# A change to a kernel

A Trainium2 kernel in Tile for eight cores. Each change is traced through the code before it is run; then its result is given, and at the end why.

## The inputs

From the reference program:

~~~python
kernel_name = 'mk_conv_seq_d1_conv_nchw512_372756'
_drawn_inputs = setup_float32
def setup_float32(seed: int = 0):
    np.random.seed(seed)
    _w = jnp.asarray
    def _rec_inputs():
        import jax
        import jax.numpy as jnp
        _gk = jax.random.key(0)
        x = 7.22e-05 + 1 * jax.random.normal(jax.random.fold_in(_gk, 1), (16, 512, 32, 32), jnp.float32)
        return x
    x = _rec_inputs()
    def _L0_conv_setup():
        import jax, jax.numpy as jnp
        import numpy as np
        NUM_GROUPS = 32
        EPS = 1e-06
        NUM_HEADS = 8
        def group_norm32(x, gamma, beta):
            b, c, h, w = x.shape
            xf = x.astype(jnp.float32).reshape(b, NUM_GROUPS, -1)
            mean = xf.mean(axis=-1, keepdims=True)
            var = xf.var(axis=-1, keepdims=True)
            xn = ((xf - mean) * jax.lax.rsqrt(var + EPS)).reshape(b, c, h, w)
            xn = xn * gamma[None, :, None, None] + beta[None, :, None, None]
            return xn.astype(x.dtype)
        key = jax.random.key(0)
        ks = jax.random.split(key, 4)
        b, c, h, w = (16, 512, 32, 32)
        x = jax.random.normal(ks[0], (b, c, h, w), dtype=jnp.float32)
        w_qkv = jax.random.normal(ks[1], (3 * c, c), dtype=jnp.float32) * (1.0 / np.sqrt(c))
        b_qkv = jnp.zeros((3 * c,), dtype=jnp.float32)
        w_proj = jax.random.normal(ks[2], (c, c), dtype=jnp.float32) * (1.0 / np.sqrt(c))
        b_proj = jnp.zeros((c,), dtype=jnp.float32)
        gamma = jnp.ones((c,), dtype=jnp.float32)
        beta = jnp.zeros((c,), dtype=jnp.float32)
        return {'x': x, 'w_qkv': w_qkv, 'b_qkv': b_qkv, 'w_proj': w_proj, 'b_proj': b_proj, 'gamma': gamma, 'beta': beta}
    _L0_conv_all = _L0_conv_setup()
    _L0_conv_in = {k: v for k, v in _L0_conv_all.items() if k in ('w_qkv', 'b_qkv', 'w_proj', 'b_proj', 'gamma', 'beta', )}
    del _L0_conv_all
    return {
        "x": x,
        "L0_conv_w_qkv": _L0_conv_in["w_qkv"],
        "L0_conv_b_qkv": _L0_conv_in["b_qkv"],
        "L0_conv_w_proj": _L0_conv_in["w_proj"],
        "L0_conv_b_proj": _L0_conv_in["b_proj"],
        "L0_conv_gamma": _L0_conv_in["gamma"],
        "L0_conv_beta": _L0_conv_in["beta"],
    }
def setup_float32(seed=0):
    import zlib
    import numpy as np
    out = dict(_drawn_inputs(seed))
    spreads = {'L0_conv_b_qkv': (0.0, 0.1),
     'L0_conv_b_proj': (0.0, 0.1),
     'L0_conv_gamma': (1.0, 0.2),
     'L0_conv_beta': (0.0, 0.1)}
    factors = {}
    for name, (base, spread) in spreads.items():
        noise = np.random.default_rng([zlib.crc32(name.encode()), seed]).standard_normal(out[name].shape)
        drawn = base * np.exp(spread * noise) if base else spread * noise
        out[name] = jnp.asarray(drawn.astype(out[name].dtype))
    for name, factor in factors.items():
        out[name] = (out[name] * factor).astype(out[name].dtype)
    return out
def setup_inputs():
    return {k: jnp.asarray(v).astype(jnp.bfloat16) for k, v in setup_float32(0).items()}
~~~

## The kernel

This version passes the check below.

~~~python
import concourse.bass as bass
import concourse.tile as tile
from concourse import mybir
from concourse.masks import make_identity
from concourse.libnrt import PhysicalAddress
from concourse.kernels.custom_comms.operand import get_peer_info
BF = mybir.dt.bfloat16
F32 = mybir.dt.float32
ACT = mybir.ActivationFunctionType
OP = mybir.AluOpType
ET = mybir.EngineType
L2P = {PhysicalAddress.from_phys(p).to_logical(): PhysicalAddress.from_phys(p) for p in range(128)}
NB = 2
NT = 4
HW = 1024
SCALE = 0.125
CYC = 3
RZ_LO = 1e-30
RZ_HI = 1e30
EPS = 1e-6
LAG1 = (14, 14, 14, 14, 14, 14, 13, 13, 12, 11, 10, 9, 8, 6, 4, 2)
SLICES = {0: [(0, 512), (512, 512)], 1: [(0, 512), (512, 256), (768, 256)]}
def input_shard_spec():
    return {"x": (("core_a", "core_b", "hbm"), None, None, None)}
class Step:
    __slots__ = ("b", "si", "n0", "ns", "pair", "ms", "unit")
class Unit:
    __slots__ = ("b", "si", "n0", "ns", "pair", "steps", "idx", "ptiles")
def build_units():
    units = []
    for b in range(NB):
        combos = []
        for si, (n0, ns) in enumerate(SLICES[b]):
            for pair in range(4):
                combos.append((si, n0, ns, pair))
        for si, n0, ns, pair in combos:
            u = Unit()
            u.b, u.si, u.n0, u.ns, u.pair, u.idx = b, si, n0, ns, pair, len(units)
            u.steps = []
            u.ptiles = {}
            units.append(u)
    steps = []
    for u in units:
        per = 512 // u.ns
        for m0 in range(0, 8, per):
            s = Step()
            s.b, s.si, s.n0, s.ns, s.pair, s.unit = u.b, u.si, u.n0, u.ns, u.pair, u
            s.ms = list(range(m0, m0 + per))
            u.steps.append(len(steps))
            steps.append(s)
    return units, steps
def kernel(tc, ins, outs):
    nc = tc.nc
    out = outs[0]
    x, wqkv, bqkv = ins["x"], ins["L0_conv_w_qkv"], ins["L0_conv_b_qkv"]
    wproj, bproj = ins["L0_conv_w_proj"], ins["L0_conv_b_proj"]
    gamma, beta = ins["L0_conv_gamma"], ins["L0_conv_beta"]
    units, steps = build_units()
    pieces = [(b, si, n0, ns) for b in range(NB) for si, (n0, ns) in enumerate(SLICES[b])]
    LAST = pieces[-1][:2]
    parts = [(p[0], p[1], p[3], c0, c1) for p in pieces for c0, c1 in ([(0, 2), (2, 4)] if p[0] == 1 else [(0, 4)])]
    SBLAND = [(1, 1), (1, 2)]
    NEAR = [(1, 2, 3), (4, 5, 6, 7)]
    land = {}
    for b, si, ns, c0, c1 in parts:
        for g in range(2):
            if (b, si) in SBLAND:
                continue
            land[b, si, c0, g] = nc.dram_tensor(f"land_{b}_{si}_{c0}_{g}", [len(NEAR[g]), (c1 - c0) * 128, ns], BF)
    redo = [nc.dram_tensor(f"redo_{b}", [8, 512, HW], BF) for b in range(NB)]
    from contextlib import ExitStack
    with ExitStack() as st:
        def pool(name, bufs=1, **kw):
            return st.enter_context(tc.tile_pool(name=name, bufs=bufs, **kw))
        const = pool("const")
        psS = pool("psS", 3, space=bass.MemoryType.PSUM)
        psM = pool("psM", 2, space=bass.MemoryType.PSUM)
        ppool = pool("ppool", 26)
        work = pool("work", 2)
        opool = pool("opool", 2)
        xs = [const.tile([128, NT, HW], BF, name=f"x{b}") for b in range(NB)]
        xn = [const.tile([128, NT, HW], BF, name=f"xn{b}") for b in range(NB)]
        wT = const.tile([128, NT, 1536], BF, name="wT")
        wpT = const.tile([128, NT, 512], BF, name="wpT")
        qk = [[const.tile([128, 2, HW], BF, name=f"qk{b}_{p}") for p in range(4)] for b in range(NB)]
        vv = [[const.tile([128, 8, 65], BF, name=f"v{b}_{m}") for m in range(8)] for b in range(NB)]
        ident = const.tile([128, 128], BF, name="ident")
        gmat = const.tile([128, 128], F32, name="gmat")
        par = const.tile([24, 128], BF, name="par")
        parT = const.tile([128, 24], F32, name="parT")
        bvb = const.tile([128, 512], BF, name="bvb")
        rzall = const.tile([128, 128], F32, name="rzall")
        def xsrc(b, t):
            return x[b, t * 128:(t + 1) * 128].rearrange("p h w -> p (h w)")
        for t in range(NT):
            nc.sync.dma_start(out=xs[0][:, t], in_=xsrc(0, t))
        nc.gpsimd.dma_start(out=par[0:4], in_=gamma.rearrange("(t p) -> t p", p=128))
        nc.gpsimd.dma_start(out=par[4:8], in_=beta.rearrange("(t p) -> t p", p=128))
        nc.gpsimd.dma_start(out=par[8:12], in_=bproj.rearrange("(t p) -> t p", p=128))
        nc.gpsimd.dma_start(out=par[12:24], in_=bqkv.rearrange("(t p) -> t p", p=128))
        for k in range(NT):
            nc.sync.dma_start(out=wT[:, k, 0:1024], in_=wqkv[0:1024, k * 128:(k + 1) * 128], transpose=True)
        for k in range(NT):
            nc.sync.dma_start(out=wT[:, k, 1024:1536], in_=wqkv[1024:1536, k * 128:(k + 1) * 128], transpose=True)
        for k in range(NT):
            nc.sync.dma_start(out=wpT[:, k, :], in_=wproj[:, k * 128:(k + 1) * 128], transpose=True)
        nc.sync.dma_start(out=bvb[:], in_=bqkv[1024:1536].rearrange("(a n) -> a n", a=1).to_broadcast([128, 512]))
        nc.sync.dma_start(out=xs[1][:], in_=x[1].rearrange("(t p) h w -> p t (h w)", p=128))
        st.enter_context(tc.manual_schedule(engines={ET.PE, ET.DVE, ET.Activation, ET.Pool}))
        make_identity(nc, ident[:])
        nc.gpsimd.memset(gmat[:], 1.0 / 16)
        nc.gpsimd.affine_select(out=gmat[:].rearrange("p (g j) -> p g j", j=16), in_=gmat[:].rearrange("p (g j) -> p g j", j=16),
                                pattern=[[-16, 8], [0, 16]], compare_op=OP.is_ge, fill=0.0, base=0, channel_multiplier=1)
        nc.gpsimd.affine_select(out=gmat[:].rearrange("p (g j) -> p g j", j=16), in_=gmat[:].rearrange("p (g j) -> p g j", j=16),
                                pattern=[[16, 8], [0, 16]], compare_op=OP.is_ge, fill=0.0, base=15, channel_multiplier=-1)
        for b in range(NB):
            for m in range(8):
                nc.gpsimd.memset(vv[b][m][:, :, 64:65], 1.0)
        def mm_tile(shape, dtype, name):
            return psM.tile(shape, dtype, name=name, tag="mm")
        wm = const.tile([128, 512], BF, name="wm")
        nc.vector.memset(wm[:], 0.0)
        epst = const.tile([128, 1], F32, name="epst")
        nc.vector.memset(epst[:], EPS)
        sq = const.tile([128, 1], F32, name="sq")
        nc.scalar.activation(sq[:], epst[:], ACT.Sqrt)
        def warm(n):
            wps = psS.tile([128, 2, 512], F32, name="wps", tag="s")
            for i in range(n):
                nc.tensor.matmul(wps[:, 0], wm[:, 0:128], wm[:], start=True, stop=True)
        warm(18)
        gT, bT, bpT, bqT = parT[:, 0:4], parT[:, 4:8], parT[:, 8:12], parT[:, 12:24]
        st2s = [const.tile([128, NT + 1, 2], F32, name=f"st2_{b}") for b in range(NB)]
        abt = [const.tile([128, 2, NT], F32, name=f"ab{b}") for b in range(NB)]
        def stat_tiles(b, halves):
            bss = {}
            for t, hs in halves:
                bss[t] = work.tile([128, 2, 6], F32, name=f"bs{t}")
                for h in hs:
                    nc.vector.bn_stats(bss[t][:, h], xs[b][:, t, h * 512:(h + 1) * 512])
            for t, hs in halves:
                nc.vector.bn_aggr(st2s[b][:, t], bss[t][:, 0:len(hs)].rearrange("p a f -> p (a f)"))
            for t, hs in halves:
                mt = st2s[b][:, t, 0:1]
                nc.vector.scalar_tensor_tensor(st2s[b][:, t, 1:2], mt, mt, st2s[b][:, t, 1:2], op0=OP.mult, op1=OP.add)
                if len(hs) == 1:
                    nc.vector.tensor_scalar(st2s[b][:, t], st2s[b][:, t], 0.5, None, op0=OP.mult)
        def stat_act(b, t, col, lo):
            junk = const.tile([128, HW], BF, name=f"junk{lo}", tag="junk")
            src = xs[b][:, t, lo:HW]
            nc.scalar.activation(junk[:, lo:HW], src, ACT.Identity, scale=1.0 / HW, accum_out=st2s[b][:, col, 0:1])
            nc.scalar.activation(junk[:, lo:HW], src, ACT.Square, scale=1.0 / 32, accum_out=st2s[b][:, col, 1:2])
        def stat_fin(b):
            st2 = st2s[b]
            gp = mm_tile([128, NT, 2], F32, "gp")
            nc.tensor.matmul(gp[:].rearrange("p t k -> p (t k)"), gmat[:], st2[:, 0:NT].rearrange("p t k -> p (t k)"), start=True, stop=(b == 1))
            if b == 0:
                nc.tensor.matmul(gp[:, NT - 1], gmat[:], st2[:, NT], start=False, stop=True)
            var = work.tile([128, NT], F32, name="var")
            gs = work.tile([128, NT, 2], F32, name="gs")
            nc.vector.tensor_copy(gs[:], gp[:])
            nc.vector.tensor_tensor(var[:], gs[:, :, 0], gs[:, :, 0], op=OP.mult)
            nc.vector.tensor_tensor(var[:], gs[:, :, 1], var[:], op=OP.subtract)
            rstd = work.tile([128, NT], F32, name="rstd")
            if b == 0:
                nc.vector.tensor_scalar(var[:], var[:], 0.0, None, op0=OP.max)
                nc.scalar.activation(rstd[:], var[:], ACT.Sqrt, bias=epst[:])
                ptp = mm_tile([128, 24], BF, "ptp")
                nc.tensor.transpose(ptp[:], par[:], ident[0:24, 0:24])
                nc.vector.tensor_copy(parT[:], ptp[:])
                warm(10)
                nc.vector.reciprocal(rstd[:], rstd[:])
            else:
                nc.vector.tensor_scalar(var[:], var[:], 0.0, EPS, op0=OP.max, op1=OP.add)
                ri = rstd[:].bitcast(mybir.dt.int32)
                nc.vector.tensor_scalar(ri, var[:].bitcast(mybir.dt.int32), 1, None, op0=OP.logical_shift_right)
                nc.vector.tensor_scalar(ri, ri, -1, 0x5F3759DF, op0=OP.mult, op1=OP.add)
                tmp = work.tile([128, NT], F32, name="tmp")
                for _ in range(3):
                    nc.gpsimd.tensor_tensor(tmp[:], rstd[:], rstd[:], op=OP.mult)
                    nc.gpsimd.tensor_tensor(tmp[:], tmp[:], var[:], op=OP.mult)
                    nc.gpsimd.tensor_scalar(tmp[:], tmp[:], -0.5, 1.5, op0=OP.mult, op1=OP.add)
                    nc.gpsimd.tensor_tensor(rstd[:], rstd[:], tmp[:], op=OP.mult)
            a, bb = abt[b][:, 0], abt[b][:, 1]
            eng = nc.vector if b == 0 else nc.gpsimd
            eng.tensor_tensor(a, rstd[:], gT, op=OP.mult)
            eng.tensor_tensor(bb, gs[:, :, 0], a, op=OP.mult)
            eng.tensor_tensor(bb, bT, bb, op=OP.subtract)
        def xnorm(b, t, h=None):
            a, bb = abt[b][:, 0], abt[b][:, 1]
            hs = slice(0, HW) if h is None else slice(h * 512, h * 512 + 512)
            if b == 0 and t == 1:
                nc.scalar.activation(xn[b][:, t, hs], xs[b][:, t, hs], ACT.Identity, bias=bb[:, t:t + 1], scale=a[:, t:t + 1])
            elif b == 0:
                nc.vector.tensor_scalar(xn[b][:, t, hs], xs[b][:, t, hs], a[:, t:t + 1], bb[:, t:t + 1], op0=OP.mult, op1=OP.add)
            else:
                nc.gpsimd.tensor_scalar(xn[b][:, t], xs[b][:, t], a[:, t:t + 1], bb[:, t:t + 1], op0=OP.mult, op1=OP.add)
        stat_act(0, 1, 1, 0)
        stat_act(0, 3, 4, 512)
        stat_tiles(0, [(0, (0, 1)), (2, (0, 1)), (3, (0,))])
        stat_fin(0)
        for h in range(2):
            for t in (0, 2, 3, 1):
                xnorm(0, t, h)
        KORD = (0, 2, 3, 1)
        def f_qk(b, pair, which, half):
            def go():
                ps = mm_tile([128, 512], F32, "qkps")
                ot = which * 4 + pair
                for k in KORD:
                    nc.tensor.matmul(ps[:], wT[:, k, ot * 128:(ot + 1) * 128], xn[b][:, k, half * 512:(half + 1) * 512],
                                     start=(k == KORD[0]), stop=(k == KORD[-1]))
                nc.vector.tensor_scalar(qk[b][pair][:, which, half * 512:(half + 1) * 512], ps[:], bqT[:, ot:ot + 1], None, op0=OP.add)
            return go
        def f_v(b, m):
            def go():
                ps = mm_tile([128, 512], F32, "vps")
                for k in range(NT):
                    nc.tensor.matmul(ps[:], xn[b][:, k, m * 128:(m + 1) * 128], wT[:, k, 1024:1536],
                                     start=(k == 0), stop=(k == NT - 1))
                nc.vector.tensor_tensor(vv[b][m][:, :, 0:64], ps[:].rearrange("p (h d) -> p h d", d=64),
                                        bvb[:].rearrange("p (h d) -> p h d", d=64), op=OP.add)
            return go
        o_tiles = {}
        oT_tiles = {}
        avs = {}
        zoff = [0]
        def f_av(u, es):
            nt = u.ns // 128
            ne = len(es)
            def go():
                av = mm_tile([128, 512], F32, "av")
                for q, e in enumerate(es):
                    for j in range(nt):
                        c = (q * nt + j) * 65
                        for m in range(8):
                            pt, off = u.ptiles[m]
                            nc.tensor.matmul(av[:, c:c + 65], pt[:, e, off + j * 128: off + (j + 1) * 128],
                                             vv[u.b][m][:, u.pair * 2 + e, :], start=(m == 0), stop=(m == 7))
                z0 = zoff[0]
                zoff[0] += ne * nt
                if es[0] == 0:
                    o_tiles[u.idx] = opool.tile([128, nt, 128], BF, name="o", tag="o")
                rz = rzall[:, z0:z0 + ne * nt].rearrange("p (e n a) -> p e n a", e=ne, a=1)
                avv = av[:, 0:ne * nt * 65].rearrange("p (e n d) -> p e n d", e=ne, d=65)
                nc.vector.reciprocal(rz, avv[:, :, :, 64:65])
                ov = o_tiles[u.idx][:, :, es[0] * 64:(es[-1] + 1) * 64].rearrange("p n (e d) -> p e n d", e=ne)
                nc.vector.tensor_tensor(ov, avv[:, :, :, 0:64], rz.to_broadcast([128, ne, nt, 64]), op=OP.mult)
            return go
        def f_tr(u):
            nt = u.ns // 128
            def go():
                key = (u.b, u.si)
                if key not in oT_tiles:
                    oT_tiles[key] = opool.tile([128, 4, u.ns], BF, name=f"oT{u.ns}", tag="oT")
                tp = mm_tile([128, u.ns], BF, "trps")
                for j in range(nt):
                    nc.tensor.transpose(tp[:, j * 128:(j + 1) * 128], o_tiles[u.idx][:, j], ident[:])
                nc.vector.tensor_copy(oT_tiles[key][:, u.pair], tp[:])
            return go
        y_tiles = {}
        def f_proj(b, si, n0, ns, ct):
            def go():
                key = (b, si)
                if ct == 0:
                    y_tiles[key] = opool.tile([128, NT, ns], BF, name=f"y{ns}", tag="y")
                ps = mm_tile([128, ns], F32, "pjps")
                for k in range(NT):
                    nc.tensor.matmul(ps[:], wpT[:, k, ct * 128:(ct + 1) * 128], oT_tiles[key][:, k], start=(k == 0), stop=(k == NT - 1))
                nc.vector.scalar_tensor_tensor(y_tiles[key][:, ct], ps[:], bpT[:, ct:ct + 1], xs[b][:, ct, n0:n0 + ns], op0=OP.add, op1=OP.add)
                if ct == NT - 1:
                    send(b, si, n0, ns, 2 * b, NT)
                elif b == 1 and ct == 1:
                    send(b, si, n0, ns, 0, 2)
            return go
        part_no = {(b, si, c0): i for i, (b, si, _, c0, _) in enumerate(parts)}
        for b, si, ns, c0, c1 in parts:
            for g in range(2):
                if (b, si) in SBLAND:
                    land[b, si, c0, g] = const.tile([128, len(NEAR[g]), c1 - c0, ns], BF, name=f"land_{b}_{si}_{c0}_{g}")
        flags = const.tile([1, 8, 16], F32, name="flags")
        cc = st.enter_context(tc.collective(replica_groups=[list(range(8))], shared_outs=[l[:] for l in land.values()] + [r[:] for r in redo] + [flags[:]],
                                            sems=2 * len(parts) + 1 + NB))
        first = [True]
        outr = out.rearrange("(q b) c h w -> b q c (h w)", b=NB)
        outv = out.rearrange("(q b) (t p) h w -> b p q t (h w)", b=NB, p=128)
        def send(b, si, n0, ns, c0, c1):
            recv = [cc.sems[2 * part_no[b, si, c0] + g] for g in range(2)]
            y = y_tiles[b, si]
            ld = [land[b, si, c0, g] for g in range(2)]
            for arm in tc.SwitchCoreId(engines=[ET.Pool, ET.SP], n=128):
                r = arm.logical % 8
                base = arm.logical - r
                if r != 0:
                    pi = get_peer_info(arm.pa, L2P[base])
                    g = 0 if r in NEAR[0] else 1
                    i = NEAR[g].index(r)
                    cc.remote_dma(ld[g][:, i] if (b, si) in SBLAND else ld[g][i].rearrange("(t p) n -> p t n", p=128), y[:, c0:c1], remote_sem=recv[g], pid=pi.peer_pid,
                                  routing_id=pi.peer_routing_id, dma_engine_mask=pi.peer_dma_mask)
                else:
                    if first[0]:
                        cc.wait_entry_barrier(synchronizes=[])
                    nc.sync.dma_start(out=outv[b][:, 0, c0:c1, n0:n0 + ns], in_=y[:, c0:c1])
                    for g in range(2):
                        tot = sum(bin(get_peer_info(L2P[base + q], arm.pa).peer_dma_mask).count("1") for q in NEAR[g])
                        cc.wait_inc(recv[g], tot, acquire=[ld[g][:]])
                        q0, q1 = NEAR[g][0], NEAR[g][-1] + 1
                        if (b, si) in SBLAND:
                            for ct in range(c0, c1):
                                nc.sync.dma_start(out=outv[b][:, q0:q1, ct, n0:n0 + ns], in_=ld[g][:, :, ct - c0])
                        else:
                            nc.sync.dma_start(out=outr[b][q0:q1, c0 * 128:c1 * 128, n0:n0 + ns], in_=ld[g][:])
            first[0] = False
        pre = []
        def last_pre(cts):
            b, si, n0, ns = pieces[-1]
            if LAST not in y_tiles:
                y_tiles[LAST] = opool.tile([128, NT, ns], BF, name="ylast", tag="y")
            for ct in cts:
                ps2 = mm_tile([128, 2, 256], F32, "pl") if ct == 2 else psS.tile([128, 2, 512], F32, name="pl", tag="s")
                pre.append(ps2[:, 0, 0:ns])
                nc.tensor.matmul(pre[ct], ident[:], xs[b][:, ct, n0:n0 + ns], start=True, stop=False)
                for k in range(3):
                    nc.tensor.matmul(pre[ct], wpT[:, k, ct * 128:(ct + 1) * 128], oT_tiles[LAST][:, k], start=False, stop=False)
        def last_fin():
            b, si, n0, ns = pieces[-1]
            y = y_tiles[LAST]
            for ct in range(NT):
                nc.tensor.matmul(pre[ct], wpT[:, 3, ct * 128:(ct + 1) * 128], oT_tiles[LAST][:, 3], start=False, stop=True)
                if ct % 2:
                    nc.scalar.activation(y[:, ct], pre[ct], ACT.Identity, bias=bpT[:, ct:ct + 1])
                    send(b, si, n0, ns, ct - 1, ct + 1)
                else:
                    nc.vector.tensor_scalar(y[:, ct], pre[ct], bpT[:, ct:ct + 1], None, op0=OP.add)
        MM = 0.263
        fill = []
        avq = []
        other = {}
        nsteps = len(steps)
        first_unit = {}
        for u in units:
            first_unit.setdefault((u.b, u.pair), u.steps[0])
        bstart = {0: 0, 1: min(u.steps[0] for u in units if u.b == 1)}
        vdone = [0, 0]
        def add(rel, dl, cost, fn, vb=None, rank=0):
            fill.append([rel, dl, len(fill), cost, fn, vb, rank])
        B1REL = 30
        half1 = {}
        for u in units:
            if u.n0 >= 512:
                half1.setdefault((u.b, u.pair), u.steps[0])
        for b in range(NB):
            for pair in range(4):
                st0 = first_unit[b, pair]
                for half in range(2):
                    for which in (1, 0):
                        if b == 0 and pair == 0 and half == 0:
                            continue
                        dl = half1[b, pair] - 3 if (half == 1 and which == 0) else st0 + 4 * half - 3
                        add(0 if b == 0 else B1REL, dl, 4 * MM, f_qk(b, pair, which, half))
            for m in range(8):
                add(0 if b == 0 else B1REL, bstart[b] + 10 + m, 4 * MM, f_v(b, m), b)
        lastu = {}
        for u in units:
            lastu[u.b, u.si] = u
            end = u.steps[-1] + 1
            nt = u.ns // 128
            n = len(u.steps)
            for es in ([(0, 1)] if nt <= 2 else [(0,), (1,)]):
                i = 4 * len(avq) + 3
                avq.append((end, i + (LAG1[(i - 67) // 4] if i >= 64 else max(16, min(24, 24 - (i - 16) * 8 // 24))), u, f_av(u, es), es[-1] == 1))
        for t in range(NT):
            other.setdefault(12 + 3 * t, []).append(lambda t=t: stat_tiles(1, [(t, (0, 1))]))
        other.setdefault(24, []).append(lambda: stat_fin(1))
        for t in range(NT):
            other.setdefault(25, []).append(lambda t=t: xnorm(1, t))
        S = {}
        def emit_qk(s):
            stp = steps[s]
            t = psS.tile([128, 2, 512], F32, name="s", tag="s")
            S[s] = t
            for i, m in enumerate(stp.ms):
                for e in range(2):
                    q = qk[stp.b][stp.pair]
                    nc.tensor.matmul(t[:, e, i * stp.ns:(i + 1) * stp.ns], q[64 * e:64 * e + 64, 1, m * 128:(m + 1) * 128],
                                     q[64 * e:64 * e + 64, 0, stp.n0:stp.n0 + stp.ns], start=True, stop=True)
        def emit_exp(s):
            stp = steps[s]
            p = ppool.tile([128, 2, 512], BF, name="p", tag="p")
            nc.scalar.activation(p[:], S[s][:], ACT.Exp, scale=SCALE)
            for i, m in enumerate(stp.ms):
                stp.unit.ptiles[m] = (p, i * stp.ns)
        PAV = 1.06
        PJ0 = (66, 84)
        future = {}
        for u in units:
            e = max(a[1] for a in avq if a[2] is u)
            future["tr", u.idx] = (e + 2, u.ns // 128 * 0.066)
            if lastu[u.b, u.si] is u:
                for ct in range(4):
                    future["pj", u.b, u.si, ct] = (PJ0[u.si] + 2 * ct if u.b == 0 else e + 4 + CYC * (ct // 2), 4 * MM * u.ns / 512)
        def rate(s):
            items = [(a[1], PAV) for a in avq] + [(f[1], f[3]) for f in fill] + list(future.values())
            items.sort()
            best, w = 0.0, 0.0
            for d, c in items:
                w += c
                best = max(best, w / max(1, (min(d, nsteps) - s) // CYC + 1))
            return best
        later = []
        def emit_av(s):
            _, _, u, fn, last = avq.pop(0)
            later.append((2, fn))
            if last:
                d, c = future.pop(("tr", u.idx))
                add(s + 1, s + CYC, c, f_tr(u), rank=4)
                if lastu[u.b, u.si] is u and (u.b, u.si) != LAST:
                    for ct in range(4):
                        d, c = future.pop(("pj", u.b, u.si, ct))
                        add(s + CYC + 1, d if u.b == 0 else s + 2 * CYC + CYC * (ct // 2), c, f_proj(u.b, u.si, u.n0, u.ns, ct), rank=3)
        for which in (1, 0):
            f_qk(0, 0, which, 0)()
        f0 = min((f for f in fill if f[0] <= 0), key=lambda f: (f[1], f[2]))
        fill.remove(f0)
        f0[4]()
        for q in range(CYC):
            emit_qk(q)
        budget = 0.0
        for c0 in range(0, nsteps, CYC):
            cyc = range(c0, min(nsteps, c0 + CYC))
            s = cyc[-1]
            for q in cyc:
                emit_exp(q)
            budget = min(budget, 0.6) + rate(s)
            for q in cyc:
                for fn in other.pop(q, []):
                    fn()
            while True:
                cand = [f for f in fill if f[0] <= s]
                f = min(cand, key=lambda f: (f[1], f[2])) if cand else None
                a = avq[0] if avq and avq[0][0] <= c0 + 1 and vdone[avq[0][2].b] == 8 else None
                if f is not None and (f[1] <= s or (budget >= f[3] * 0.5 and not (a and a[1] <= f[1]))):
                    fill.remove(f)
                    if f[5] is not None:
                        vdone[f[5]] += 1
                    later.append((f[6], f[4]))
                    budget -= f[3]
                elif a is not None and (a[1] <= s or budget >= PAV / 2):
                    emit_av(s)
                    budget -= PAV
                else:
                    break
            for _, fn in sorted(later, key=lambda it: it[0]):
                fn()
            later.clear()
            for q in range(s + 1, min(nsteps, s + 1 + CYC)):
                emit_qk(q)
        assert len(avq) <= 1 and all(f[3] < 0.4 for f in fill), (len(avq), fill)
        for f in sorted(fill, key=lambda f: (f[1], f[2])):
            f[4]()
        fill.clear()
        last_pre((0, 1, 2))
        while avq:
            emit_av(nsteps)
        for _, fn in later:
            fn()
        last_pre((3,))
        for f in fill:
            f[4]()
        last_fin()
        g1 = const.tile([128, 128], F32, name="g1")
        g2 = const.tile([128, 128], F32, name="g2")
        gs = const.tile([128, 1], F32, name="gsum")
        ones = const.tile([128, 1], F32, name="ones")
        mine = const.tile([1, 16], F32, name="mine")
        tot = const.tile([1, 1], F32, name="tot")
        toti = const.tile([1, 1], mybir.dt.int32, name="toti")
        nc.vector.memset(ones[:], 1.0)
        nc.vector.tensor_scalar(g1[:], rzall[:], RZ_LO, None, op0=OP.is_ge)
        nc.vector.scalar_tensor_tensor(g2[:], rzall[:], RZ_HI, g1[:], op0=OP.is_le, op1=OP.mult)
        nc.vector.tensor_reduce(gs[:], g2[:], axis=mybir.AxisListType.X, op=OP.add)
        cnt = mm_tile([1, 1], F32, "cnt")
        nc.tensor.matmul(cnt[:], gs[:], ones[:], start=True, stop=True)
        nc.vector.tensor_copy(mine[:], cnt[:].to_broadcast([1, 16]))
        fsem = cc.sems[2 * len(parts)]
        inc = cc.remote_dma_broadcast_einops(flags[:], mine[:], remote_sem=fsem, repeat="R p f -> S p R f")
        cc.wait_inc(fsem, inc, acquire=[flags[:]])
        nc.vector.tensor_reduce(tot[:], flags[:, :, 0], axis=mybir.AxisListType.X, op=OP.add)
        nc.vector.tensor_copy(toti[:], tot[:])
        good = nc.values_load(toti[0:1, 0:1], min_val=0, max_val=8 * 128 * 128)
        def slow(b):
            y = xn[b]
            with tc.For_i(0, HW, 128) as n0:
                oT = opool.tile([128, 4, 128], BF, name="oTs", tag="oT")
                for pair in range(4):
                    o = opool.tile([128, 1, 128], BF, name="os", tag="o")
                    qs = work.tile([128, 128], BF, name="qs")
                    nc.vector.tensor_copy(qs[:], qk[b][pair][:, 0, bass.ds(n0, 128)])
                    for e in range(2):
                        h = slice(64 * e, 64 * e + 64)
                        sc = psS.tile([128, 2, 512], F32, name="sc", tag="s")
                        for m in range(2):
                            nc.tensor.matmul(sc[:, m], qs[h], qk[b][pair][h, 1, m * 512:(m + 1) * 512], start=True, stop=True)
                        scf = sc[:].rearrange("p a f -> p (a f)")
                        mx = work.tile([128, 1], F32, name="mx")
                        nc.vector.tensor_reduce(mx[:], scf, axis=mybir.AxisListType.X, op=OP.max)
                        nc.vector.tensor_scalar(mx[:], mx[:], -SCALE, None, op0=OP.mult)
                        p = ppool.tile([128, 2, 512], BF, name="ps", tag="p")
                        pf = p[:].rearrange("p a f -> p (a f)")
                        nc.scalar.activation(pf, scf, ACT.Exp, scale=SCALE, bias=mx[:])
                        pt = mm_tile([128, 8, 128], BF, "pts")
                        for m in range(8):
                            nc.tensor.transpose(pt[:, m], pf[:, m * 128:(m + 1) * 128], ident[:])
                        pts = ppool.tile([128, 8, 128], BF, name="ptsb", tag="p")
                        nc.vector.tensor_copy(pts[:], pt[:])
                        av = mm_tile([128, 512], F32, "avs")
                        for m in range(8):
                            nc.tensor.matmul(av[:, 0:65], pts[:, m], vv[b][m][:, pair * 2 + e, :], start=(m == 0), stop=(m == 7))
                        rz = work.tile([128, 1], F32, name="rzs")
                        nc.vector.reciprocal(rz[:], av[:, 64:65])
                        nc.vector.tensor_scalar(o[:, 0, h], av[:, 0:64], rz[:], None, op0=OP.mult)
                    tp = mm_tile([128, 128], BF, "tps")
                    nc.tensor.transpose(tp[:], o[:, 0], ident[:])
                    nc.vector.tensor_copy(oT[:, pair], tp[:])
                for ct in range(NT):
                    ps = mm_tile([128, 128], F32, "pjs")
                    for k in range(NT):
                        nc.tensor.matmul(ps[:], wpT[:, k, ct * 128:(ct + 1) * 128], oT[:, k], start=(k == 0), stop=(k == NT - 1))
                    nc.vector.scalar_tensor_tensor(y[:, ct, bass.ds(n0, 128)], ps[:], bpT[:, ct:ct + 1], xs[b][:, ct, bass.ds(n0, 128)], op0=OP.add, op1=OP.add)
            recv = cc.sems[2 * len(parts) + 1 + b]
            for arm in tc.SwitchCoreId(engines=[ET.Pool, ET.SP], n=128):
                r = arm.logical % 8
                base = arm.logical - r
                if r != 0:
                    pi = get_peer_info(arm.pa, L2P[base])
                    cc.remote_dma(redo[b][r].rearrange("(t p) n -> p t n", p=128), y[:], remote_sem=recv, pid=pi.peer_pid,
                                  routing_id=pi.peer_routing_id, dma_engine_mask=pi.peer_dma_mask)
                else:
                    tot_r = sum(bin(get_peer_info(L2P[base + q], arm.pa).peer_dma_mask).count("1") for q in range(1, 8))
                    nc.sync.dma_start(out=outv[b][:, 0], in_=y[:])
                    cc.wait_inc(recv, tot_r, acquire=[redo[b][:]])
                    nc.sync.dma_start(out=outr[b][1:8], in_=redo[b][1:8])
        with tc.If(good != 8 * 128 * 128, preferred_fallthrough_block=False):
            for b in range(NB):
                slow(b)
~~~

## The check

Each version is built for the chip and then run in the instruction-level simulator with its race detector on. The run must end, and the outputs must be finite and agree with the reference within bounds. A version can fail by a data race, a semaphore race, a deadlock, NaN or inf, wrong values, a read of memory that it has not written, or a refusal by the build. The simulator fills memory that was never written with NaN and refuses most reads of bytes that still belong to an earlier tile. Tile gives a tile its slot at its first write; tiles of one tag take their slots in the order in which the code first writes them, while other ready work may be reordered; a deadlock over slots is found when the kernel is built.

## Change 1, to the kernel above

~~~diff
--- before.py
+++ after.py
@@ -78,6 +78,7 @@
         ppool = pool("ppool", 26)
         work = pool("work", 2)
         opool = pool("opool", 2)
+        oopool = pool("oopool", 3)
         xs = [const.tile([128, NT, HW], BF, name=f"x{b}") for b in range(NB)]
         xn = [const.tile([128, NT, HW], BF, name=f"xn{b}") for b in range(NB)]
         wT = const.tile([128, NT, 1536], BF, name="wT")
@@ -228,24 +229,38 @@
         def f_av(u, es):
             nt = u.ns // 128
             ne = len(es)
-            def go():
-                av = mm_tile([128, 512], F32, "av")
-                for q, e in enumerate(es):
-                    for j in range(nt):
-                        c = (q * nt + j) * 65
-                        for m in range(8):
-                            pt, off = u.ptiles[m]
-                            nc.tensor.matmul(av[:, c:c + 65], pt[:, e, off + j * 128: off + (j + 1) * 128],
-                                             vv[u.b][m][:, u.pair * 2 + e, :], start=(m == 0), stop=(m == 7))
+            groups = [(q, e, j) for q, e in enumerate(es) for j in range(nt)]
+            def mm(av, q, e, j, m, start, stop):
+                c = (q * nt + j) * 65
+                pt, off = u.ptiles[m]
+                nc.tensor.matmul(av[:, c:c + 65], pt[:, e, off + j * 128: off + (j + 1) * 128],
+                                 vv[u.b][m][:, u.pair * 2 + e, :], start=start, stop=stop)
+            def evac(av):
                 z0 = zoff[0]
                 zoff[0] += ne * nt
                 if es[0] == 0:
-                    o_tiles[u.idx] = opool.tile([128, nt, 128], BF, name="o", tag="o")
+                    o_tiles[u.idx] = oopool.tile([128, nt, 128], BF, name="o", tag="o")
                 rz = rzall[:, z0:z0 + ne * nt].rearrange("p (e n a) -> p e n a", e=ne, a=1)
                 avv = av[:, 0:ne * nt * 65].rearrange("p (e n d) -> p e n d", e=ne, d=65)
                 nc.vector.reciprocal(rz, avv[:, :, :, 64:65])
                 ov = o_tiles[u.idx][:, :, es[0] * 64:(es[-1] + 1) * 64].rearrange("p n (e d) -> p e n d", e=ne)
                 nc.vector.tensor_tensor(ov, avv[:, :, :, 0:64], rz.to_broadcast([128, ne, nt, 64]), op=OP.mult)
+            def go():
+                av = mm_tile([128, 512], F32, "av")
+                for g in groups:
+                    for m in range(8):
+                        mm(av, *g, m, m == 0, m == 7)
+                evac(av)
+            def tail(between):
+                av = mm_tile([128, 512], F32, "av")
+                for m0, m1, fn in ((0, 4, between[0]), (4, 6, between[1]), (6, 8, None)):
+                    for m in range(m0, m1):
+                        for g in groups:
+                            mm(av, *g, m, m == 0 and g == groups[0], m == 7 and g == groups[-1])
+                    if fn:
+                        fn()
+                evac(av)
+            go.tail = tail
             return go
         def f_tr(u):
             nt = u.ns // 128
@@ -311,17 +326,18 @@
                         else:
                             nc.sync.dma_start(out=outr[b][q0:q1, c0 * 128:c1 * 128, n0:n0 + ns], in_=ld[g][:])
             first[0] = False
-        pre = []
+        pre = {}
         def last_pre(cts):
             b, si, n0, ns = pieces[-1]
             if LAST not in y_tiles:
                 y_tiles[LAST] = opool.tile([128, NT, ns], BF, name="ylast", tag="y")
             for ct in cts:
                 ps2 = mm_tile([128, 2, 256], F32, "pl") if ct == 2 else psS.tile([128, 2, 512], F32, name="pl", tag="s")
-                pre.append(ps2[:, 0, 0:ns])
-                nc.tensor.matmul(pre[ct], ident[:], xs[b][:, ct, n0:n0 + ns], start=True, stop=False)
+                pre[ct] = ps2[:, 0, 0:ns]
+                if ct % 2:
+                    nc.tensor.matmul(pre[ct], ident[:], xs[b][:, ct, n0:n0 + ns], start=True, stop=False)
                 for k in range(3):
-                    nc.tensor.matmul(pre[ct], wpT[:, k, ct * 128:(ct + 1) * 128], oT_tiles[LAST][:, k], start=False, stop=False)
+                    nc.tensor.matmul(pre[ct], wpT[:, k, ct * 128:(ct + 1) * 128], oT_tiles[LAST][:, k], start=(k == 0 and ct % 2 == 0), stop=False)
         def last_fin():
             b, si, n0, ns = pieces[-1]
             y = y_tiles[LAST]
@@ -331,7 +347,7 @@
                     nc.scalar.activation(y[:, ct], pre[ct], ACT.Identity, bias=bpT[:, ct:ct + 1])
                     send(b, si, n0, ns, ct - 1, ct + 1)
                 else:
-                    nc.vector.tensor_scalar(y[:, ct], pre[ct], bpT[:, ct:ct + 1], None, op0=OP.add)
+                    nc.vector.scalar_tensor_tensor(y[:, ct], pre[ct], bpT[:, ct:ct + 1], xs[b][:, ct, n0:n0 + ns], op0=OP.add, op1=OP.add)
         MM = 0.263
         fill = []
         avq = []
@@ -417,7 +433,7 @@
                 if lastu[u.b, u.si] is u and (u.b, u.si) != LAST:
                     for ct in range(4):
                         d, c = future.pop(("pj", u.b, u.si, ct))
-                        add(s + CYC + 1, d if u.b == 0 else s + 2 * CYC + CYC * (ct // 2), c, f_proj(u.b, u.si, u.n0, u.ns, ct), rank=3)
+                        add(s + CYC + 1 + (CYC if u.b and ct > 1 else 0), d if u.b == 0 else s + 2 * CYC + CYC * (ct // 2), c, f_proj(u.b, u.si, u.n0, u.ns, ct), rank=3)
         for which in (1, 0):
             f_qk(0, 0, which, 0)()
         f0 = min((f for f in fill if f[0] <= 0), key=lambda f: (f[1], f[2]))
@@ -432,18 +448,21 @@
             for q in cyc:
                 emit_exp(q)
             budget = min(budget, 0.6) + rate(s)
+            vready = [v == 8 for v in vdone]
+            tr_done = False
             for q in cyc:
                 for fn in other.pop(q, []):
                     fn()
             while True:
-                cand = [f for f in fill if f[0] <= s]
+                cand = [f for f in fill if f[0] <= s and not (f[6] == 4 and tr_done)]
                 f = min(cand, key=lambda f: (f[1], f[2])) if cand else None
-                a = avq[0] if avq and avq[0][0] <= c0 + 1 and vdone[avq[0][2].b] == 8 else None
+                a = avq[0] if avq and avq[0][0] <= c0 + 1 and vready[avq[0][2].b] else None
                 if f is not None and (f[1] <= s or (budget >= f[3] * 0.5 and not (a and a[1] <= f[1]))):
                     fill.remove(f)
                     if f[5] is not None:
                         vdone[f[5]] += 1
                     later.append((f[6], f[4]))
+                    tr_done = tr_done or f[6] == 4
                     budget -= f[3]
                 elif a is not None and (a[1] <= s or budget >= PAV / 2):
                     emit_av(s)
@@ -455,15 +474,15 @@
             later.clear()
             for q in range(s + 1, min(nsteps, s + 1 + CYC)):
                 emit_qk(q)
-        assert len(avq) <= 1 and all(f[3] < 0.4 for f in fill), (len(avq), fill)
+        assert len(avq) == 1, (len(avq), fill)
         for f in sorted(fill, key=lambda f: (f[1], f[2])):
             f[4]()
         fill.clear()
-        last_pre((0, 1, 2))
-        while avq:
-            emit_av(nsteps)
-        for _, fn in later:
-            fn()
+        last_pre((0, 2))
+        fn = avq[0][3]
+        emit_av(nsteps)
+        later.clear()
+        fn.tail((lambda: last_pre((1,)), None))
         last_pre((3,))
         for f in fill:
             f[4]()
@@ -493,7 +512,7 @@
             with tc.For_i(0, HW, 128) as n0:
                 oT = opool.tile([128, 4, 128], BF, name="oTs", tag="oT")
                 for pair in range(4):
-                    o = opool.tile([128, 1, 128], BF, name="os", tag="o")
+                    o = oopool.tile([128, 1, 128], BF, name="os", tag="o")
                     qs = work.tile([128, 128], BF, name="qs")
                     nc.vector.tensor_copy(qs[:], qk[b][pair][:, 0, bass.ds(n0, 128)])
                     for e in range(2):
~~~

### Trace

1. The hunks in order.
 - Pool `oopool` (3 slots) takes tag `o` from `opool`.
 - `f_av` is split into `mm`, `evac`, `go` and `tail`. `tail` uses one `mm` bank with a single start flag.
 - `pre` becomes a dict, and even `ct` lose the identity matmul. `last_fin` adds `xs` for them on VectorE.
 - `f_proj` for `ct` 2 and 3 of batch 1 is released `CYC` later.
 - `vready` is frozen per cycle, and `tr_done` admits one transpose per cycle.
 - The assertion becomes `len(avq) == 1`, the ending is reordered, and `slow` uses `oopool`.

2. Space, bytes per partition.
 - `xs` and `xn` 32768, `wT` 12288, `wpT` 4096, `qk` 32768, `vv` 16640: 98560.
 - `ident` 256, `gmat` 512, `par` 256, `parT` 96, `bvb` 1024, `rzall` 512, `wm` 1024, `junk` 2048: 104288.
 - SBUF landing: four parts of 3072 + 4096 make 28672: 132960.
 - `ppool` 26 × 2048 = 53248: 186208.
 - `opool` before: `o` 2048, `oT` 8192, `y` 8192: 204640.
 - `g1` and `g2` 1024, `flags` 512, `work` about 1400, small tiles about 700: near 208300.
 - The change adds one slot, 1024, giving about 209300. The Trainium skill's SBUF page gives about 208 KiB usable, 212992 bytes. It fits with about 3.6 KB left.

3. Accumulation in `tail`. The last unit has `ns = 256`, so `nt = 2`, `ne = 2`, and `groups` = (0,0,0), (0,0,1), (1,1,0), (1,1,1) at columns 0, 65, 130 and 195, each 65 wide. The bank holds 260 of 512 columns. `m == 0 and g == groups[0]` starts only once. Would a missing start on groups 2 to 4 add stale data? The Trainium skill's PSUM page says that a first matmul clears the written bits of the whole bank on the quadrants it writes, and that a later matmul overwrites where the bit is clear. All groups write 128 partitions. At m = 0 the other three groups find clear bits and overwrite; m = 1 to 7 add. Columns are disjoint, and TensorE matmuls complete in program order. The old start flags would have been wrong with the groups interleaved; this flagging is the idiom that the page gives.

4. Stop flags. Only the last group at m = 7 stops. The same page says that `last_mm` has no effect. `evac(av)` comes after all the matmuls, so the read depends on every write of the tile.

5. Slots at the end. `last_pre((0, 2))` takes one `s` slot and one `mm` slot. `av` takes the second `mm` slot. `between[0]` runs `last_pre((1,))`, a second `s` slot, in another bank, so it clears no bits of `av`. `between[1]` is None and is guarded by `if fn`. `last_pre((3,))` takes the third `s` slot, whose earlier owner was consumed by an exp already issued. `f_tr` then needs an `mm` slot: `pl` still holds one, and `av` frees the other after `evac`. No cycle.

6. The accumulators. For even `ct`, `start=(k == 0 and ct % 2 == 0)` starts at k = 0. For odd `ct` the identity matmul starts. `last_fin` finishes with k = 3. `scalar_tensor_tensor(y, pre[ct], bpT, xs, add, add)` has one PSUM tensor, one SBUF tensor and a `[128,1]` scalar, which is legal. The residual is added exactly once on each path. `pre` is filled for 0, 2, 1, 3 before `last_fin` reads it.

7. `fn = avq[0][3]`, then `emit_av(nsteps)` pops it, queues `f_tr` in `fill` and appends `fn` to `later`; `later.clear()` prevents a second run. `zoff` advances once. `f_tr` runs after `tail`, so `o_tiles` exists.

8. `len(avq) == 1`: the last entry has `end` 128, and the last `c0` is 126, so `avq[0][0] <= c0 + 1` is 128 <= 127, false. Entry 30 has end 124 and deadline 123 + 4 = 127, forced at s = 127; entry 29 has deadline 125. Exactly one is left.

9. `vready` only delays an `av` until the cycle after the last `f_v`. Deadlines of `f_v` are 10 to 17 for batch 0, and the first `av` has 27. For batch 1 they are 74 to 81 against 81, so a delay of one cycle is harmless.

10. `tr_done`. Ranks run `av` (2), projection (3), transpose (4) within a cycle. Could a projection be issued before the transpose it reads? In batch 1 an `av` at s puts its transpose at s + 1 with deadline s + 3, and the first projections (`ct` 0 and 1) at s + 4 with deadline s + 6. Undisturbed, they land at s + 3 and s + 6. A transpose put off by one cycle would land at s + 6 with the projection, and rank 3 would go first, reading `oT_tiles[key][:, 3]` unwritten. So a backlog at the last pair of a slice would matter.

11. Backlog for 512-wide slices needs two closing `av` of different units in one cycle. Closing entries are two apart, so that is three `av`, 3.18 of budget. The sum of work gives about 2.3 per cycle plus a carry of 0.6. This looks unreachable.

12. Slice (1,1), entries 24 to 27, each closing. Deadlines are 111, 114, 117, 120; earliest cycles by `end` 100, 104, 108, 112 are s = 101, 107, 110, 113. A plausible run: 23 and 24 at 104, 25 at 107, 26 at 110 beside two projections of slice (1,0), two more projections at 113, 27 at 116. Transposes: 23 at 107, 24 at 110, 25 at 113, 26 at 116, 27 at 119. Projections of (1,1) come at 122. This holds. With 27 already at 113 the transpose would slip to 119 and meet its projection there. At 113 two forced projections cost 2.1 of about 2.2, leaving less than `PAV / 2`. The margin is thin, and exact budgets are not formed by hand.

13. Buffers under backlog. Three `o` slots cover one transposed late plus two new; a fourth live tile would need a backlog of two. In the plausible run, `o` of 27 at 116 comes while 26 is live and 25 is already transposed. `oT` of the last slice reuses the slot of (1,0), whose projections are due by 119 even if entry 23 waits until 110; the first transpose of entry 28 comes at 122 or later.

14. The delay of `ct` 2 and 3 leaves `send(..., 0, 2)` at `ct` 1 and the other send at `ct` 3 in order. The leftover `fill` is sorted by deadline, so transposes precede their projections there. `slow` gets its `os` tiles from `oopool`, shape within the slot.

15. Weighing: the tail's accumulation, slots, space and assertion close. The riskiest new access is the projection's read of `oT_tiles[key][:, 3]` in slice (1,1) under `tr_done`; what separates it from its writer is `add(s + CYC + 1 ...` against a transpose due at s + 3, with one cycle of slack. The estimated schedule keeps that slack, so a pass is forecast; failing there would show as a read of unwritten memory.

Verdict before the run: it passes the check (chance of passing: 69 in 100).

### Result

The version passed the check.

## Why change 1 passed

A near version deadlocked:

~~~text
concourse.bass_interp.DeadlockException: Deadlock detected!
Tile o_2702 (needed by I-2704, InstTensorTensor from kernel.py::246) is waiting for a slot of tag 'o' (without tag= or offset=, a tile's tag is its name) of pool 'opool' (bufs=2); all of that tag's slots are held by o_2582, o_2639.
Tile pjps_2712 (needed by I-2713, InstMatmult from kernel.py::283) is waiting for a slot of tag 'mm' of pool 'psM' (bufs=2); all of that tag's slots are held by av_2669, pjps_2706.
If the tiles on a line above must be live at the same time, raise bufs= for their tag or give some of them another tag.
[cut]
~~~

From that version to this one:

~~~diff
--- before.py
+++ after.py
@@ -79,4 +79,5 @@
         work = pool("work", 2)
         opool = pool("opool", 2)
+        oopool = pool("oopool", 3)
         xs = [const.tile([128, NT, HW], BF, name=f"x{b}") for b in range(NB)]
         xn = [const.tile([128, NT, HW], BF, name=f"xn{b}") for b in range(NB)]
@@ -239,5 +240,5 @@
                 zoff[0] += ne * nt
                 if es[0] == 0:
-                    o_tiles[u.idx] = opool.tile([128, nt, 128], BF, name="o", tag="o")
+                    o_tiles[u.idx] = oopool.tile([128, nt, 128], BF, name="o", tag="o")
                 rz = rzall[:, z0:z0 + ne * nt].rearrange("p (e n a) -> p e n a", e=ne, a=1)
                 avv = av[:, 0:ne * nt * 65].rearrange("p (e n d) -> p e n d", e=ne, d=65)
@@ -256,5 +257,5 @@
                     for m in range(m0, m1):
                         for g in groups:
-                            mm(av, *g, m, m == 0 and g == groups[0], m == 7)
+                            mm(av, *g, m, m == 0 and g == groups[0], m == 7 and g == groups[-1])
                     if fn:
                         fn()
@@ -512,5 +513,5 @@
                 oT = opool.tile([128, 4, 128], BF, name="oTs", tag="oT")
                 for pair in range(4):
-                    o = opool.tile([128, 1, 128], BF, name="os", tag="o")
+                    o = oopool.tile([128, 1, 128], BF, name="os", tag="o")
                     qs = work.tile([128, 128], BF, name="qs")
                     nc.vector.tensor_copy(qs[:], qk[b][pair][:, 0, bass.ds(n0, 128)])
~~~

The easiest place to break was the supply of `o` slots. `tr_done` admits one transpose per cycle, and within a cycle `av` (rank 2) and projections (rank 3) are issued before the transpose (rank 4). A closing `av` can therefore need a new `o` while two earlier ones still await transposes. `oopool = pool("oopool", 3)` provides that third slot.

The near version kept `o` in `opool` with two. Its message shows o_2702 waiting while o_2582 and o_2639 hold both. I-2704 is likely the multiply in `evac`, so VectorE stops there and neither av_2669 nor pjps_2706 is drained. Then pjps_2712 has no `mm` slot, so TensorE likely stops at I-2713, ahead of the transposes that would free an `o`.

The trace's own step 12 schedule fits. At 110, `av` 26 is issued while tiles 24 and 25 are untransposed, with two projections of slice (1,0) before the transpose. That these are the message's tiles is likely, not printed.

The rule comes from the message: all tiles of a tag live at once need that many slots. The hunk on the last `m == 7` changes only a stop flag, which the printed message does not involve; by the PSUM page `last_mm` has no observable effect on hardware, but that does not settle what the simulator makes of it.

On a chip. No chip run of this version is shown, and a pass in the simulator leaves that open.

The trace in hindsight. The forecast was right. Step 13 reached the deciding resource and its bound of three slots holds, but it checked only `o` of 27 at 116. In the step 12 schedule every slot is used at 107, where 23, 24 and 25 are live, and again at 110, where 24, 25 and 26 are; only at 110 do two projections also come before the transpose. Step 15 instead ranked the projection's read of `oT_tiles` as the riskiest access, so the `o` slots were not named as the main risk. Steps 11 and 12 rest on estimated budgets. The pass settles, for this schedule in the simulator, the doubt of step 10 about a projection overtaking its transpose, the assertion in step 8 and the space in step 2.

To carry over. When a change limits how often a consumer may be issued while its producer still goes first in each cycle, count the tiles live at every producer, including the one being written, against the tag's slots. Check as well whether the stalled engine holds the slots the consumer needs.
